# Schedule constants for the turn of each block's own first-half layer-1 piece in the hand-synchronised DLRM tower

A Trainium2 kernel in raw Bass, reviewed for correctness before it was run.

## The reference

~~~python
import numpy as np
import jax
import jax.numpy as jnp
def _softmax(x, axis=-1):
    return jax.nn.softmax(x, axis=axis)
def _gelu(x):
    return jax.nn.gelu(x, approximate=True)
def _silu(x):
    return jax.nn.silu(x)
def _sigmoid(x):
    return jax.nn.sigmoid(x)
def _layernorm(x, axis=-1, eps=1e-05):
    m = jnp.mean(x, axis=axis, keepdims=True)
    v = jnp.var(x, axis=axis, keepdims=True)
    return (x - m) / jnp.sqrt(v + eps)
def _scatter_add(tgt, idx, src, axis=0):
    return tgt.at[idx].add(src)
def _segment_sum(src, seg, n):
    return jax.ops.segment_sum(src, seg, n)
kernel_name = 'mk_dlrm_tower_d1_rec_r8_a443b3'
def setup_inputs(seed: int=0):
    np.random.seed(seed)
    _w = jnp.asarray
    def _rec_inputs():
        import jax
        import jax.numpy as jnp
        _tk = jax.random.key(seed)
        dense_ctx = jax.random.normal(jax.random.fold_in(_tk, 190), (512, 16), jnp.float32)
        ids = jnp.stack([jax.random.randint(jax.random.fold_in(_tk, 200 + f), (512,), 0, v, jnp.int32) for f, v in enumerate([1250, 1250, 1250, 1250, 1250, 1250, 12500, 1000, 1250, 1250, 1250, 1000, 12500, 1000, 1000, 1250, 12500, 1000, 12500, 12500, 1250, 1250, 1250, 1000, 1000, 1000, 1250, 1000, 1000, 1000, 12500, 1250])], axis=1)
        tbl_0 = 0.05 * jax.random.normal(jax.random.fold_in(_tk, 500 + 0), (1250, 256), jnp.float32)
        tbl_1 = 0.05 * jax.random.normal(jax.random.fold_in(_tk, 500 + 1), (1250, 256), jnp.float32)
        tbl_2 = 0.05 * jax.random.normal(jax.random.fold_in(_tk, 500 + 2), (1250, 256), jnp.float32)
        tbl_3 = 0.05 * jax.random.normal(jax.random.fold_in(_tk, 500 + 3), (1250, 256), jnp.float32)
        tbl_4 = 0.05 * jax.random.normal(jax.random.fold_in(_tk, 500 + 4), (1250, 256), jnp.float32)
        tbl_5 = 0.05 * jax.random.normal(jax.random.fold_in(_tk, 500 + 5), (1250, 256), jnp.float32)
        tbl_6 = 0.05 * jax.random.normal(jax.random.fold_in(_tk, 500 + 6), (12500, 256), jnp.float32)
        tbl_7 = 0.05 * jax.random.normal(jax.random.fold_in(_tk, 500 + 7), (1000, 256), jnp.float32)
        tbl_8 = 0.05 * jax.random.normal(jax.random.fold_in(_tk, 500 + 8), (1250, 256), jnp.float32)
        tbl_9 = 0.05 * jax.random.normal(jax.random.fold_in(_tk, 500 + 9), (1250, 256), jnp.float32)
        tbl_10 = 0.05 * jax.random.normal(jax.random.fold_in(_tk, 500 + 10), (1250, 256), jnp.float32)
        tbl_11 = 0.05 * jax.random.normal(jax.random.fold_in(_tk, 500 + 11), (1000, 256), jnp.float32)
        tbl_12 = 0.05 * jax.random.normal(jax.random.fold_in(_tk, 500 + 12), (12500, 256), jnp.float32)
        tbl_13 = 0.05 * jax.random.normal(jax.random.fold_in(_tk, 500 + 13), (1000, 256), jnp.float32)
        tbl_14 = 0.05 * jax.random.normal(jax.random.fold_in(_tk, 500 + 14), (1000, 256), jnp.float32)
        tbl_15 = 0.05 * jax.random.normal(jax.random.fold_in(_tk, 500 + 15), (1250, 256), jnp.float32)
        tbl_16 = 0.05 * jax.random.normal(jax.random.fold_in(_tk, 500 + 16), (12500, 256), jnp.float32)
        tbl_17 = 0.05 * jax.random.normal(jax.random.fold_in(_tk, 500 + 17), (1000, 256), jnp.float32)
        tbl_18 = 0.05 * jax.random.normal(jax.random.fold_in(_tk, 500 + 18), (12500, 256), jnp.float32)
        tbl_19 = 0.05 * jax.random.normal(jax.random.fold_in(_tk, 500 + 19), (12500, 256), jnp.float32)
        tbl_20 = 0.05 * jax.random.normal(jax.random.fold_in(_tk, 500 + 20), (1250, 256), jnp.float32)
        tbl_21 = 0.05 * jax.random.normal(jax.random.fold_in(_tk, 500 + 21), (1250, 256), jnp.float32)
        tbl_22 = 0.05 * jax.random.normal(jax.random.fold_in(_tk, 500 + 22), (1250, 256), jnp.float32)
        tbl_23 = 0.05 * jax.random.normal(jax.random.fold_in(_tk, 500 + 23), (1000, 256), jnp.float32)
        tbl_24 = 0.05 * jax.random.normal(jax.random.fold_in(_tk, 500 + 24), (1000, 256), jnp.float32)
        tbl_25 = 0.05 * jax.random.normal(jax.random.fold_in(_tk, 500 + 25), (1000, 256), jnp.float32)
        tbl_26 = 0.05 * jax.random.normal(jax.random.fold_in(_tk, 500 + 26), (1250, 256), jnp.float32)
        tbl_27 = 0.05 * jax.random.normal(jax.random.fold_in(_tk, 500 + 27), (1000, 256), jnp.float32)
        tbl_28 = 0.05 * jax.random.normal(jax.random.fold_in(_tk, 500 + 28), (1000, 256), jnp.float32)
        tbl_29 = 0.05 * jax.random.normal(jax.random.fold_in(_tk, 500 + 29), (1000, 256), jnp.float32)
        tbl_30 = 0.05 * jax.random.normal(jax.random.fold_in(_tk, 500 + 30), (12500, 256), jnp.float32)
        tbl_31 = 0.05 * jax.random.normal(jax.random.fold_in(_tk, 500 + 31), (1250, 256), jnp.float32)
        _rk = jax.random.fold_in(_tk, 7)
        W_top1 = 0.0441942 * jax.random.normal(jax.random.fold_in(_tk, 801), (512, 512), jnp.float32)
        W_top2 = 0.0441942 * jax.random.normal(jax.random.fold_in(_tk, 802), (512, 256), jnp.float32)
        W_top3 = 0.0625 * jax.random.normal(jax.random.fold_in(_tk, 803), (256, 1), jnp.float32)
        b_top1 = jnp.zeros((512,), jnp.float32)
        b_top2 = jnp.zeros((256,), jnp.float32)
        return (dense_ctx, ids, tbl_0, tbl_1, tbl_2, tbl_3, tbl_4, tbl_5, tbl_6, tbl_7, tbl_8, tbl_9, tbl_10, tbl_11, tbl_12, tbl_13, tbl_14, tbl_15, tbl_16, tbl_17, tbl_18, tbl_19, tbl_20, tbl_21, tbl_22, tbl_23, tbl_24, tbl_25, tbl_26, tbl_27, tbl_28, tbl_29, tbl_30, tbl_31, W_top1, b_top1, W_top2, b_top2, W_top3)
    dense_ctx, ids, tbl_0, tbl_1, tbl_2, tbl_3, tbl_4, tbl_5, tbl_6, tbl_7, tbl_8, tbl_9, tbl_10, tbl_11, tbl_12, tbl_13, tbl_14, tbl_15, tbl_16, tbl_17, tbl_18, tbl_19, tbl_20, tbl_21, tbl_22, tbl_23, tbl_24, tbl_25, tbl_26, tbl_27, tbl_28, tbl_29, tbl_30, tbl_31, W_top1, b_top1, W_top2, b_top2, W_top3 = _rec_inputs()
    def _L0_rec_setup():
        import jax, jax.numpy as jnp
        import numpy as np
        B, N, D = (1024, 32, 256)
        key = jax.random.key(seed)
        x = jax.random.normal(key, (B, N, D), dtype=jnp.float32)
        return {'x': x}
    _L0_rec_all = _L0_rec_setup()
    _L0_rec_in = {k: v for k, v in _L0_rec_all.items() if k in ()}
    del _L0_rec_all
    return {'dense_ctx': dense_ctx, 'ids': ids, 'tbl_0': tbl_0, 'tbl_1': tbl_1, 'tbl_2': tbl_2, 'tbl_3': tbl_3, 'tbl_4': tbl_4, 'tbl_5': tbl_5, 'tbl_6': tbl_6, 'tbl_7': tbl_7, 'tbl_8': tbl_8, 'tbl_9': tbl_9, 'tbl_10': tbl_10, 'tbl_11': tbl_11, 'tbl_12': tbl_12, 'tbl_13': tbl_13, 'tbl_14': tbl_14, 'tbl_15': tbl_15, 'tbl_16': tbl_16, 'tbl_17': tbl_17, 'tbl_18': tbl_18, 'tbl_19': tbl_19, 'tbl_20': tbl_20, 'tbl_21': tbl_21, 'tbl_22': tbl_22, 'tbl_23': tbl_23, 'tbl_24': tbl_24, 'tbl_25': tbl_25, 'tbl_26': tbl_26, 'tbl_27': tbl_27, 'tbl_28': tbl_28, 'tbl_29': tbl_29, 'tbl_30': tbl_30, 'tbl_31': tbl_31, 'W_top1': W_top1, 'b_top1': b_top1, 'W_top2': W_top2, 'b_top2': b_top2, 'W_top3': W_top3}
def reference(dense_ctx, ids, tbl_0, tbl_1, tbl_2, tbl_3, tbl_4, tbl_5, tbl_6, tbl_7, tbl_8, tbl_9, tbl_10, tbl_11, tbl_12, tbl_13, tbl_14, tbl_15, tbl_16, tbl_17, tbl_18, tbl_19, tbl_20, tbl_21, tbl_22, tbl_23, tbl_24, tbl_25, tbl_26, tbl_27, tbl_28, tbl_29, tbl_30, tbl_31, W_top1, b_top1, W_top2, b_top2, W_top3):
    import jax
    import jax.numpy as jnp
    def _L0_rec_ref(x):
        import jax, jax.numpy as jnp
        import numpy as np
        B, N, D = (1024, 32, 256)
        b, n, d = x.shape
        iu, ju = jnp.triu_indices(n, k=1)
        dots = jnp.einsum('bnd,bmd->bnm', x, x)
        return dots[:, iu, ju]
    e = jnp.stack([tbl_0[ids[:, 0]], tbl_1[ids[:, 1]], tbl_2[ids[:, 2]], tbl_3[ids[:, 3]], tbl_4[ids[:, 4]], tbl_5[ids[:, 5]], tbl_6[ids[:, 6]], tbl_7[ids[:, 7]], tbl_8[ids[:, 8]], tbl_9[ids[:, 9]], tbl_10[ids[:, 10]], tbl_11[ids[:, 11]], tbl_12[ids[:, 12]], tbl_13[ids[:, 13]], tbl_14[ids[:, 14]], tbl_15[ids[:, 15]], tbl_16[ids[:, 16]], tbl_17[ids[:, 17]], tbl_18[ids[:, 18]], tbl_19[ids[:, 19]], tbl_20[ids[:, 20]], tbl_21[ids[:, 21]], tbl_22[ids[:, 22]], tbl_23[ids[:, 23]], tbl_24[ids[:, 24]], tbl_25[ids[:, 25]], tbl_26[ids[:, 26]], tbl_27[ids[:, 27]], tbl_28[ids[:, 28]], tbl_29[ids[:, 29]], tbl_30[ids[:, 30]], tbl_31[ids[:, 31]]], axis=1)
    z = _L0_rec_ref(e)
    z = z.reshape(z.shape[0], -1)
    h = jnp.concatenate([z, dense_ctx], axis=1)
    h = jnp.maximum(h @ W_top1 + b_top1, 0.0)
    h = jnp.maximum(h @ W_top2 + b_top2, 0.0)
    y = h @ W_top3
    return y
_drawn_inputs = setup_inputs
def setup_inputs(seed=0):
    import zlib
    import numpy as np
    out = dict(_drawn_inputs(seed))
    spreads = {'b_top1': (0.0, 0.1), 'b_top2': (0.0, 0.1)}
    factors = {}
    for name, (base, spread) in spreads.items():
        noise = np.random.default_rng([zlib.crc32(name.encode()), seed]).standard_normal(out[name].shape)
        drawn = base * np.exp(spread * noise) if base else spread * noise
        out[name] = jnp.asarray(drawn.astype(out[name].dtype))
    for name, factor in factors.items():
        out[name] = (out[name] * factor).astype(out[name].dtype)
    return out
~~~

## The kernel before

This version passed the check below.

~~~python
from contextlib import ExitStack
import concourse.bass as bass
from concourse import mybir
F32 = mybir.dt.float32
I32 = mybir.dt.int32
ALU = mybir.AluOpType
ACT = mybir.ActivationFunctionType
P = 128
BATCH = 512
FIELDS = 32
DIM = 256
DENSE = 16
HID1 = 512
HID2 = 256
KC = DIM // P
SPG = P // FIELDS
GPQ = 8
QS = GPQ * SPG
QUARTERS = 4
BLOCK = QUARTERS * QS
BLOCKS = BATCH // BLOCK
GROUPS = BATCH // SPG
SLOTS = QUARTERS * GPQ
PPQ = GPQ // 2
PAIRS = QUARTERS * PPQ
JQ = P // FIELDS
JJ = FIELDS // JQ
N1 = HID1 // P
N2 = HID2 // P
WARM = 10
NEXT_L1, NEXT_TURN, L2, L3 = 1, 3, 4, 6
OWN_L1, OWN_TURN = 9, 11
LAST_L1, LAST_TURN = 13, 14
LAST_PIECES = 2 * (BLOCKS - 1)
EARLY = BLOCK - QS
TU = HID2 // SPG
def dlrm_tower(nc, ids, tables, dense, w1, w2, b2, w3, tail, out):
    ctx = ExitStack()
    with ctx:
        def sb(name, shape, dt=F32):
            return ctx.enter_context(nc.sbuf_tensor(name, shape, dt))
        def ps(name, shape):
            return ctx.enter_context(nc.psum_tensor(name, shape, F32))
        def sem(name):
            return ctx.enter_context(nc.semaphore(name))
        ids_sb = sb("ids_sb", [P, GROUPS + 1], I32)
        row_idx = sb("row_idx", [P, GROUPS], I32)
        idx_now = sb("idx_now", [P, SLOTS], I32)
        ident = sb("ident", [P, P])
        rows = sb("rows", [P, SLOTS, DIM])
        e_t = sb("e_t", [P, 2, 2, KC, P])
        z = sb("z", [P, JJ, BLOCK])
        dense_sb = sb("dense_sb", [FIELDS, BATCH])
        w1_sb = sb("w1_sb", [P, JJ, HID1])
        w2_sb = sb("w2_sb", [P, N1, HID2])
        w3_sb = sb("w3_sb", [P, N2])
        b2_sb = sb("b2_sb", [P, N2])
        h1_s = sb("h1_s", [P, HID1 // 2])
        h1 = sb("h1", [P, N1, BLOCK])
        h2 = sb("h2", [P, N2, BLOCK])
        y_sb = sb("y_sb", [1, BATCH])
        tail_sb = sb("tail_sb", [P, HID2 + 2 * QS + TU])
        b2_row = tail_sb[:, 0:HID2]
        one_row = tail_sb[:, HID2:HID2 + QS]
        tile_sum = tail_sb[:, HID2 + QS:HID2 + 2 * QS]
        w3_tile = tail_sb[:, HID2 + 2 * QS:]
        h2_w3 = sb("h2_w3", [P, TU])
        y_part = sb("y_part", [P, 1])
        t_ps = ps("t_ps", [P, 2, 2, KC, P])
        g_ps = ps("g_ps", [P, 2, GPQ, P])
        dve_ps = ps("dve_ps", [P, 512])
        act_ps = ps("act_ps", [P, 512])
        h1_acc = dve_ps[:, 0:HID1 // 2]
        turned_acc = act_ps[:, 0:HID1 // 2]
        h2_acc = [ps_[:, HID1 // 2:][:, :BLOCK] for ps_ in (dve_ps, act_ps)]
        y_acc = dve_ps[0:1, HID1 // 2 + BLOCK:][:, :BLOCK]
        h2_early = [g_ps[:, 0, n * GPQ // 2, 0:EARLY] for n in range(2)]
        y_early = g_ps[0:1, 0, 1, 0:EARLY]
        h2_last = t_ps[:, 0, 0, 0, 0:TU]
        y_last = t_ps[0:1, 1, 0, 0, 0:QS]
        ids_loaded = sem("ids_loaded")
        idx_first = sem("idx_first")
        idx_all = sem("idx_all")
        slots_free = [sem(f"slots_free{q}") for q in range(QUARTERS)]
        ident_zeroed = sem("ident_zeroed")
        ident_ready = sem("ident_ready")
        dense_loaded = sem("dense_loaded")
        w1_loaded = sem("w1_loaded")
        top_loaded = sem("top_loaded")
        gathered = [sem(f"gathered{s}") for s in range(SLOTS)]
        transposed = sem("transposed")
        e_dve = sem("e_dve")
        e_act = sem("e_act")
        grams = sem("grams")
        z_dve = sem("z_dve")
        z_act = sem("z_act")
        mm1 = sem("mm1")
        relu1 = sem("relu1")
        turned = sem("turned")
        h1_kept = sem("h1_kept")
        mm2 = sem("mm2")
        h2_dve = sem("h2_dve")
        h2_act = sem("h2_act")
        mm3 = sem("mm3")
        y_ready = sem("y_ready")
        e_last = sem("e_last")
        grams_half = sem("grams_half")
        mm2_early = sem("mm2_early")
        h2_early_dve = sem("h2_early_dve")
        h2_early_act = sem("h2_early_act")
        mm3_early = sem("mm3_early")
        y_early_ready = sem("y_early_ready")
        mm2_last = sem("mm2_last")
        y_part_ready = sem("y_part_ready")
        stored = sem("stored")
        block = ctx.enter_context(nc.Block())
        @block.sync
        def _(sp):
            sp.dma_start(ids_sb[:], ids).then_inc(ids_loaded, 16)
            sp.dma_start(dense_sb[:], dense).then_inc(dense_loaded, 16)
            for jj in range(JJ):
                sp.wait_ge(gathered[jj], 16)
                sp.dma_start(w1_sb[:, jj], w1[:, jj]).then_inc(w1_loaded, 16)
            for dst, src in ((w2_sb, w2), (b2_sb, b2), (w3_sb, w3), (tail_sb, tail)):
                sp.dma_start(dst[:], src).then_inc(top_loaded, 16)
            sp.wait_ge(y_early_ready, 1)
            sp.wait_ge(y_ready, BLOCKS)
            sp.dma_start(out, y_sb[:]).then_inc(stored, 16)
            sp.wait_ge(stored, 16)
        @block.gpsimd
        def _(pool):
            nc.gpsimd.memset(ident[:], 0.0).then_inc(ident_zeroed, 1)
            pool.wait_ge(ident_zeroed, 1)
            nc.gpsimd.affine_select(out=ident[:], in_=ident[:], compare_op=ALU.not_equal, fill=1.0,
                                    base=0, pattern=[[-1, P]], channel_multiplier=1).then_inc(ident_ready, 1)
            pool.wait_ge(idx_first, 1)
            def gather(s):
                nc.gpsimd.indirect_dma_start(
                    out=rows[:, s, :], out_offset=None, in_=tables,
                    in_offset=bass.IndirectOffsetOnAxis(ap=idx_now[:, s:s + 1], axis=0),
                ).then_inc(gathered[s], 16)
            for s in range(SLOTS):
                gather(s)
            with pool.Fori(1, BLOCKS) as b:
                for s in range(SLOTS):
                    if s % GPQ == 0:
                        pool.wait_ge(idx_first, 1)
                        pool.wait_ge(slots_free[s // GPQ], b)
                    gather(s)
        @block.tensor
        def _(pe):
            def transpose_group(b, s, pair):
                pe.wait_ge(gathered[s], 16 * (b + 1))
                for i in range(KC):
                    last = nc.tensor.transpose(t_ps[:, pair, s % 2, i], rows[:, s, i * P:(i + 1) * P], ident[:])
                return last
            def transpose_pair(b, k):
                transpose_group(b, 2 * k, k % 2)
                transpose_group(b, 2 * k + 1, k % 2).then_inc(transposed, 1)
            def tiled_gram(s, pair):
                acc = g_ps[:, s // GPQ % 2, s % GPQ]
                for i in range(KC):
                    e = e_t[:, pair, s % 2, i]
                    for q in range(SPG):
                        lane = slice(q * FIELDS, (q + 1) * FIELDS)
                        last = nc.tensor.matmul(acc[lane, lane], e[:, lane], e[:, lane],
                                                start=(i == 0), stop=(i == KC - 1))
                return last
            def gram_pair(b, k, first=False, tiled=False):
                pe.wait_ge(e_act if k % 2 else e_dve, b * (PAIRS // 2) + k // 2 + 1)
                quarter = k // PPQ
                if k % PPQ == 0 and not (first and quarter < 2):
                    pe.wait_ge(z_dve, b * QUARTERS + quarter - 1)
                    pe.wait_ge(z_act, b * QUARTERS + quarter - 1)
                for s in (2 * k, 2 * k + 1):
                    if tiled:
                        last = tiled_gram(s, k % 2)
                        continue
                    for i in range(KC):
                        e = e_t[:, k % 2, s % 2, i]
                        last = nc.tensor.matmul(g_ps[:, quarter % 2, s % GPQ], e, e,
                                                start=(i == 0), stop=(i == KC - 1))
                if k % PPQ == PPQ - 1:
                    last.then_inc(grams, 1)
                elif tiled and k == PAIRS - 3:
                    last.then_inc(grams_half, 1)
            def layer1(tiles, at, samples):
                units = HID1 // tiles
                for jj in range(JJ):
                    for t in range(tiles):
                        last = nc.tensor.matmul(h1_acc[t * samples:(t + 1) * samples, 0:units],
                                                z[:, jj, at:at + samples],
                                                w1_sb[:, jj, t * units:(t + 1) * units],
                                                start=(jj == 0), stop=(jj == JJ - 1))
                last.then_inc(mm1, 1)
            def piece(b, half):
                pe.wait_ge(z_dve, QUARTERS * b + 2 * (half + 1))
                pe.wait_ge(z_act, QUARTERS * b + 2 * (half + 1))
                layer1(2, half * 2 * QS, 2 * QS)
            def quarter_piece(q):
                pe.wait_ge(z_dve, QUARTERS * (BLOCKS - 1) + q + 1)
                pe.wait_ge(z_act, QUARTERS * (BLOCKS - 1) + q + 1)
                layer1(SPG, q * QS, QS)
            def turn(p, first=False, units=HID1 // 2):
                pe.wait_ge(relu1, p + 1)
                if not first:
                    pe.wait_ge(h1_kept, p)
                for u in range(0, units, P):
                    last = nc.tensor.transpose(turned_acc[:, u:u + P], h1_s[:, u:u + P], ident[:])
                last.then_inc(turned, 1)
            def layer2():
                for n in range(N2):
                    for i in range(N1):
                        last = nc.tensor.matmul(h2_acc[n], w2_sb[:, i, n * P:(n + 1) * P], h1[:, i],
                                                start=(i == 0), stop=(i == N1 - 1))
                last.then_inc(mm2, 1)
            def layer3(b):
                pe.wait_ge(h2_dve, b + 1)
                pe.wait_ge(h2_act, b + 1)
                for i in range(N2):
                    last = nc.tensor.matmul(y_acc, w3_sb[:, i:i + 1], h2[:, i],
                                            start=(i == 0), stop=(i == N2 - 1))
                last.then_inc(mm3, 1)
            def network(b, k, first=False):
                if not first:
                    if k == NEXT_L1:
                        piece(b - 1, 1)
                    elif k == NEXT_TURN:
                        turn(2 * b - 1)
                    elif k == L2:
                        pe.wait_ge(h1_kept, 2 * b)
                        layer2()
                    elif k == L3:
                        layer3(b - 1)
                if k == OWN_L1:
                    if not first:
                        pe.wait_ge(y_ready, b)
                    piece(b, 0)
                elif k == OWN_TURN:
                    turn(2 * b, first)
            def layer2_early(n, parts):
                for i in parts:
                    last = nc.tensor.matmul(h2_early[n], w2_sb[:, i, n * P:(n + 1) * P], h1[:, i, 0:EARLY],
                                            start=(i == 0), stop=(i == N1 - 1))
                if i == N1 - 1:
                    last.then_inc(mm2_early, 1)
            def layer2_last():
                for t in range(SPG):
                    nc.tensor.matmul(h2_last[t * QS:(t + 1) * QS], one_row, b2_row[:, t * TU:(t + 1) * TU],
                                     start=True, stop=False)
                for i in range(N1):
                    for t in range(SPG):
                        last = nc.tensor.matmul(h2_last[t * QS:(t + 1) * QS], h1[:, i, EARLY:],
                                                w2_sb[:, i, t * TU:(t + 1) * TU], start=False, stop=(i == N1 - 1))
                last.then_inc(mm2_last, 1)
            def turn_quarter(q):
                pe.wait_ge(relu1_quarter, q + 1)
                if q > 0:
                    pe.wait_ge(h1_kept, q)
                nc.tensor.transpose(turned_acc, h1_s[:], ident[:]).then_inc(turned, 1)
            pe.wait_ge(ident_ready, 1)
            for _ in range(WARM):
                nc.tensor.matmul(dve_ps[:, 0:P], ident[:], ident[:], start=True, stop=True)
            for k in range(PAIRS):
                transpose_pair(0, k)
                if k > 0:
                    gram_pair(0, k - 1, first=True)
                if k == OWN_L1:
                    pe.wait_ge(w1_loaded, 16 * JJ)
                network(0, k, first=True)
            pe.wait_ge(top_loaded, 16 * 4)
            with pe.Fori(1, BLOCKS - 1) as b:
                for k in range(PAIRS):
                    transpose_pair(b, k)
                    gram_pair(b, k - 1) if k else gram_pair(b - 1, PAIRS - 1)
                    network(b, k)
            last_b = BLOCKS - 1
            for k in range(PAIRS - 1):
                transpose_pair(last_b, k)
                gram_pair(last_b, k - 1, tiled=k > 8) if k else gram_pair(last_b - 1, PAIRS - 1)
                network(last_b, k)
                if k == LAST_L1:
                    quarter_piece(QUARTERS - 2)
                elif k == LAST_TURN:
                    turn(LAST_PIECES + 1, units=P)
            transpose_group(last_b, SLOTS - 2, 1).then_inc(transposed, 1)
            gram_pair(last_b, PAIRS - 2, tiled=True)
            transpose_group(last_b, SLOTS - 1, 0).then_inc(transposed, 1)
            pe.wait_ge(e_act, BLOCKS * PAIRS // 2)
            tiled_gram(SLOTS - 2, 1)
            pe.wait_ge(e_last, 1)
            tiled_gram(SLOTS - 1, 0).then_inc(grams, 1)
            pe.wait_ge(h1_kept, LAST_PIECES + 2)
            layer2_early(0, range(N1))
            quarter_piece(QUARTERS - 1)
            layer2_early(1, range(N1 // 2))
            turn(LAST_PIECES + 2, units=P)
            layer2_early(1, range(N1 // 2, N1))
            pe.wait_ge(h1_kept, LAST_PIECES + 3)
            layer2_last()
            pe.wait_ge(h2_early_dve, 1)
            pe.wait_ge(h2_early_act, 1)
            for i in range(N2):
                last = nc.tensor.matmul(y_early, w3_sb[:, i:i + 1], h2[:, i, 0:EARLY],
                                        start=(i == 0), stop=(i == N2 - 1))
            last.then_inc(mm3_early, 1)
            pe.wait_ge(y_part_ready, 1)
            nc.tensor.matmul(y_last, y_part[:], tile_sum, start=True, stop=True).then_inc(mm3, 1)
        def move(copy, quarter, sample_quads, groups=range(GPQ)):
            for sq in sample_quads:
                for jq in range(JQ):
                    lo = 1 if jq == 0 else 0
                    col = FIELDS * sq + JJ * jq
                    src = g_ps[FIELDS * sq:FIELDS * (sq + 1), quarter % 2, groups[0]:groups[-1] + 1, col + lo:col + JJ]
                    at = quarter * QS + sq * GPQ
                    dst = z[FIELDS * jq:FIELDS * (jq + 1), lo:JJ, at + groups[0]:at + groups[-1] + 1]
                    last = copy(dst.rearrange("p j g -> p g j"), src)
            return last
        @block.vector
        def _(dve):
            dve.wait_ge(ids_loaded, 16)
            for dst, n, done in ((idx_now, SLOTS, idx_first), (row_idx, GROUPS, idx_all)):
                nc.vector.tensor_tensor(dst[:], ids_sb[:, 0:n], ids_sb[:, GROUPS:].to_broadcast([P, n]),
                                        ALU.add).then_inc(done, 1)
            def copy_pair(b, k):
                dve.wait_ge(transposed, b * PAIRS + k + 1)
                nc.vector.tensor_copy(e_t[:, k % 2], t_ps[:, k % 2]).then_inc(e_dve, 1)
            def move_quarter(b, q):
                dve.wait_ge(grams, b * QUARTERS + q + 1)
                move(nc.vector.tensor_copy, q, range(SPG // 2)).then_inc(z_dve, 1)
            def relu_h1(p, units=HID1 // 2):
                dve.wait_ge(mm1, p + 1)
                nc.vector.tensor_scalar(h1_s[:, 0:units], h1_acc[:, 0:units], 0.0, None, ALU.max).then_inc(relu1, 1)
            def relu2(b):
                dve.wait_ge(mm2, b + 1)
                nc.vector.tensor_scalar(h2[:, 0], h2_acc[0], b2_sb[:, 0:1], 0.0,
                                        ALU.add, ALU.max).then_inc(h2_dve, 1)
            def keep_y(b):
                dve.wait_ge(mm3, b + 1)
                nc.vector.tensor_copy(y_sb[:, bass.ds(b * BLOCK, BLOCK)], y_acc).then_inc(y_ready, 1)
            def run(b, first=False, is_last=False):
                for k in range(0, PAIRS, 2):
                    copy_pair(b, k)
                    if k % PPQ == 0:
                        if k > 0:
                            move_quarter(b, k // PPQ - 1)
                        elif not first:
                            move_quarter(b - 1, QUARTERS - 1)
                    if not first:
                        if NEXT_L1 // 2 == k // 2:
                            relu_h1(2 * b - 1)
                        elif L2 // 2 == k // 2:
                            relu2(b - 1)
                        elif L3 // 2 == k // 2:
                            keep_y(b - 1)
                    if OWN_L1 // 2 == k // 2:
                        relu_h1(2 * b)
                    elif is_last and LAST_L1 // 2 == k // 2:
                        relu_h1(LAST_PIECES + 1, P)
                    elif is_last and k == PAIRS - 2:
                        dve.wait_ge(grams_half, 1)
                        move(nc.vector.tensor_copy, QUARTERS - 1, range(SPG // 2), range(GPQ // 2))
            run(0, first=True)
            dve.wait_ge(top_loaded, 16 * 4)
            with dve.Fori(1, BLOCKS - 1) as b:
                run(b)
            run(BLOCKS - 1, is_last=True)
            dve.wait_ge(transposed, BLOCKS * PAIRS + 1)
            nc.vector.tensor_copy(e_t[:, 0, 1], t_ps[:, 0, 1]).then_inc(e_last, 1)
            dve.wait_ge(grams, BLOCKS * QUARTERS)
            move(nc.vector.tensor_copy, QUARTERS - 1, range(SPG // 2), range(GPQ // 2, GPQ)).then_inc(z_dve, 1)
            dve.wait_ge(mm2_early, 1)
            nc.vector.tensor_scalar(h2[:, 0, 0:EARLY], h2_early[0], b2_sb[:, 0:1], 0.0,
                                    ALU.add, ALU.max).then_inc(h2_early_dve, 1)
            relu_h1(LAST_PIECES + 2, P)
            dve.wait_ge(mm2_last, 1)
            nc.vector.scalar_tensor_tensor(out=h2_w3[:], in0=h2_last, scalar=0.0, in1=w3_tile, op0=ALU.max,
                                           op1=ALU.mult, accum_out=y_part[:]).then_inc(y_part_ready, 1)
            dve.wait_ge(mm3, BLOCKS)
            nc.vector.tensor_copy(y_sb[:, BATCH - QS:], y_last).then_inc(y_ready, 1)
        @block.scalar
        def _(act):
            def copy_pair(b, k):
                act.wait_ge(transposed, b * PAIRS + k + 1)
                nc.scalar.copy(e_t[:, k % 2], t_ps[:, k % 2]).then_inc(e_act, 1)
            def move_quarter(b, q):
                act.wait_ge(grams, b * QUARTERS + q + 1)
                nc.scalar.copy(z[0:FIELDS, 0, q * QS:(q + 1) * QS],
                               dense_sb[:, bass.ds(b * BLOCK + q * QS, QS)])
                move(nc.scalar.copy, q, range(SPG // 2, SPG)).then_inc(z_act, 1)
            def relu2(b):
                act.wait_ge(mm2, b + 1)
                nc.scalar.activation(h2[:, 1], h2_acc[1], ACT.Relu, bias=b2_sb[:, 1:2]).then_inc(h2_act, 1)
            def keep_h1(p, at, samples, tiles):
                act.wait_ge(turned, p + 1)
                turns = N1 // tiles
                src = turned_acc[:, 0:turns * P].rearrange("p (u t s) -> p t u s", u=turns, t=tiles)
                dst = h1[:, :, at:at + samples].rearrange("p (t u) s -> p t u s", u=turns)
                for u in range(turns):
                    last = nc.scalar.copy(dst[:, :, u], src[:, :, u])
                last.then_inc(h1_kept, 1)
            def keep_piece(b, half):
                keep_h1(2 * b + half, half * 2 * QS, 2 * QS, 2)
            def refresh(b, q):
                nc.scalar.copy(idx_now[:, q * GPQ:(q + 1) * GPQ],
                               row_idx[:, bass.ds((b + 1) * SLOTS + q * GPQ, GPQ)]).then_inc(slots_free[q], 1)
            def run(b, first=False, is_last=False):
                for k in range(1, PAIRS, 2):
                    if is_last and k == PAIRS - 1:
                        keep_h1(LAST_PIECES + 1, (QUARTERS - 2) * QS, QS, SPG)
                        act.wait_ge(grams_half, 1)
                        nc.scalar.copy(z[0:FIELDS, 0, EARLY:], dense_sb[:, BATCH - QS:])
                        move(nc.scalar.copy, QUARTERS - 1, range(SPG // 2, SPG), range(GPQ // 2))
                        act.wait_ge(transposed, BLOCKS * PAIRS)
                        nc.scalar.copy(e_t[:, 1, 0], t_ps[:, 1, 0]).then_inc(e_act, 1)
                        continue
                    if k % PPQ == 1:
                        if k > PPQ:
                            move_quarter(b, k // PPQ - 1)
                        elif not first:
                            move_quarter(b - 1, QUARTERS - 1)
                    if k == L2 + 1 and not first:
                        relu2(b - 1)
                    copy_pair(b, k)
                    if k % PPQ == PPQ - 1 and not is_last:
                        refresh(b, k // PPQ)
                    if k == NEXT_TURN and not first:
                        keep_piece(b - 1, 1)
                    elif k == OWN_TURN:
                        keep_piece(b, 0)
            act.wait_ge(dense_loaded, 16)
            act.wait_ge(idx_all, 1)
            run(0, first=True)
            act.wait_ge(top_loaded, 16 * 4)
            with act.Fori(1, BLOCKS - 1) as b:
                run(b)
            run(BLOCKS - 1, is_last=True)
            act.wait_ge(grams, BLOCKS * QUARTERS)
            move(nc.scalar.copy, QUARTERS - 1, range(SPG // 2, SPG), range(GPQ // 2, GPQ)).then_inc(z_act, 1)
            keep_h1(LAST_PIECES + 2, EARLY, QS, SPG)
            act.wait_ge(mm2_early, 2)
            nc.scalar.activation(h2[:, 1, 0:EARLY], h2_early[1], ACT.Relu, bias=b2_sb[:, 1:2]
                                 ).then_inc(h2_early_act, 1)
            act.wait_ge(mm3_early, 1)
            nc.scalar.copy(y_sb[:, BATCH - BLOCK:BATCH - QS], y_early).then_inc(y_early_ready, 1)
def kernel(**inputs):
    import numpy as np
    import concourse.bacc as bacc
    from concourse.bass_utils import run_bass_kernel_spmd
    tables = [np.asarray(inputs[f"tbl_{f}"]) for f in range(FIELDS)]
    starts = np.concatenate([[0], np.cumsum([t.shape[0] for t in tables])[:-1]]).astype(np.int32)
    ids = np.asarray(inputs["ids"]).reshape(BATCH // QS, SPG, GPQ, FIELDS).transpose(1, 3, 0, 2)
    ids = np.concatenate([ids.reshape(P, GROUPS), np.tile(starts, SPG).reshape(P, 1)], axis=1)
    w1 = np.asarray(inputs["W_top1"])
    pairs = FIELDS * (FIELDS - 1) // 2
    first, second = np.triu_indices(FIELDS, k=1)
    w1_z = np.zeros((JQ, FIELDS, JJ, HID1), w1.dtype)
    w1_z[second // JJ, first, second % JJ] = w1[:pairs]
    w1_z[0, :DENSE, 0] = w1[pairs:]
    w1_z[0, DENSE, 0] = np.asarray(inputs["b_top1"])
    dense = np.zeros((FIELDS, BATCH), np.asarray(inputs["dense_ctx"]).dtype)
    dense[:DENSE] = np.asarray(inputs["dense_ctx"]).T
    dense[DENSE] = 1.0
    b2, w3 = np.asarray(inputs["b_top2"]), np.asarray(inputs["W_top3"])
    tail = np.zeros((P, HID2 + 2 * QS + TU), w1.dtype)
    tail[0, :HID2] = b2
    tail[0, HID2:HID2 + QS] = 1.0
    tail[:, HID2 + QS:HID2 + 2 * QS] = np.tile(np.eye(QS), (SPG, 1))
    tail[:, HID2 + 2 * QS:] = np.repeat(w3.reshape(SPG, TU), QS, axis=0)
    arrays = {
        "ids": ids,
        "tables": np.concatenate(tables, axis=0),
        "dense": dense,
        "w1": w1_z.reshape(P, JJ, HID1),
        "w2": np.ascontiguousarray(np.asarray(inputs["W_top2"]).reshape(N1, P, HID2).transpose(1, 0, 2)),
        "b2": np.ascontiguousarray(b2.reshape(N2, P).T),
        "w3": np.ascontiguousarray(w3.reshape(N2, P).T),
        "tail": tail,
    }
    nc = bacc.Bacc("TRN2", target_bir_lowering=False, num_devices=1)
    args = [nc.dram_tensor(name, a.shape, mybir.dt.from_np(a.dtype), kind="ExternalInput").ap()
            for name, a in arrays.items()]
    out = nc.dram_tensor("y", (1, BATCH), F32, kind="ExternalOutput").ap()
    dlrm_tower(nc, *args, out)
    result = run_bass_kernel_spmd(nc, [arrays], core_ids=[0])
    return result.results[0]["y"].reshape(BATCH, 1)
~~~

## The change

The kernel gathers embedding rows, forms pairwise dot products and runs a three-layer top network, with five engines coordinated by explicit semaphores. The network work of each 128-sample block is slotted between the sixteen transpose/gram pair steps of that block and the next. This revision moves the turn (transpose back to unit-major layout) of a block's first layer-1 half one pair step earlier. It should then follow the layer-1 matmuls directly, so that `h1` is ready sooner.

~~~diff
--- before.py
+++ after.py
@@ -28,9 +28,9 @@
 N1 = HID1 // P
 N2 = HID2 // P
 WARM = 10
 NEXT_L1, NEXT_TURN, L2, L3 = 1, 3, 4, 6
-OWN_L1, OWN_TURN = 9, 11
+OWN_L1, OWN_TURN = 9, 10
 LAST_L1, LAST_TURN = 13, 14
 LAST_PIECES = 2 * (BLOCKS - 1)
 EARLY = BLOCK - QS
 TU = HID2 // SPG
~~~

## The check

The check is the build for the chip, then a run in the instruction-level simulator with its race detector on. The run must end, and the outputs must be finite and agree with the reference within bounds. The ways it can end:

A. it passes
B. a data race: two accesses to the same memory (SBUF, PSUM or DRAM) that nothing orders, a PSUM bank conflict among them
C. a semaphore race: a wait that different increments can meet, or an increment or clear that is not ordered with a wait and can change what the wait sees
D. deadlock or hang: instructions wait on each other for ever, whether the build finds the cycle, the simulator stops, or the run times out
E. NaN or inf turns up in an output or on the way
F. wrong values: finite, but they differ from the reference by more than the check allows
G. a read of memory that was never written or still holds another tile's data, or an access out of bounds
H. the build refuses the kernel: no space, an operand or instruction that the hardware rules do not allow, or a check of the builder such as low-precision accumulation
I. the chip stops the program with an error

## The review, before the run

Sizes: `SPG`=4, `QS`=32, `BLOCK`=128, `BLOCKS`=4, `PAIRS`=16, `PPQ`=4. The only edit is `OWN_TURN` from 11 to 10. Two engines read that name, so both uses need tracing.

**PE use.** `network` runs for every k from 0 to 15 (0 to 14 in the last block). `elif k == OWN_TURN: turn(2 * b, first)` therefore now fires at k=10.
- `turn(0, first=True)` waits for `relu1` ≥ 1. DVE's `relu_h1(2 * b)` sits in its k=8 step, because `OWN_L1 // 2 == k // 2` gives 4.
- That relu waits for `mm1` ≥ 1, which `piece(0, 0)` produces at PE k=9. The piece needs `z_dve` and `z_act` ≥ 2, which come from DVE's k=8 step and ACT's k=9 step.
- No cycle arises here. The transpose runs and `turned` becomes 1.

**ACT use.** `run` iterates `for k in range(1, PAIRS, 2)`, so k takes only 1, 3, 5, …, 15. The consumer is `elif k == OWN_TURN: keep_piece(b, 0)`, an exact equality. With `OWN_TURN`=10 it never holds, whereas 11 did. DVE's tests divide by 2 and tolerate either parity; this one does not. ACT therefore emits no `keep_piece(b, 0)` in any block, and the increments of `h1_kept` for even pieces disappear. This is the place that deserves the least trust.

**Consequence in block 1, with counts.**
- PE k=1: `piece(0, 1)` needs z counts of 4. DVE at k=0 and ACT at k=1 run `move_quarter(0, 3)`, so it proceeds and `mm1`=2.
- DVE k=0: `relu_h1(1)` raises `relu1` to 2.
- PE k=3: `transpose_pair(1, 3)` raises `transposed` to 20, then `gram_pair(1, 2)` runs. `turn(1)` passes `relu1` ≥ 2 and reaches `pe.wait_ge(h1_kept, p)` with p=1. `h1_kept` is 0.
- ACT k=3: `copy_pair(1, 3)` is satisfied by `transposed`=20, and `refresh(1, 0)` runs. `keep_piece(0, 1)` then calls `keep_h1(1, …)`, which waits for `turned` ≥ 2. `turned` is 1, and only PE's `turn(1)` can raise it.

PE waits for ACT's `h1_kept`, and ACT waits for PE's `turned`. No other line increments either semaphore. DVE stops at `copy_pair(1, 4)`, needing `transposed` ≥ 21. The pool engine gathers quarter 0 for block 2, then stops at `slots_free[1]` ≥ 2. SP stops at `y_early_ready`. All five engines are blocked.

**Could something else fail first?**
- `h1` columns 0 to 63 are now never written, so `layer2` would read unwritten memory. It sits at k=4 behind `pe.wait_ge(h1_kept, 2 * b)`, after the stuck k=3, so it is not reached.
- `h1_acc`: `piece(0, 1)` overwrites it after PE has passed `relu1` ≥ 1 in `turn(0)`, so DVE's read is finished.
- `h1_s`: DVE rewrites it after `mm1` ≥ 2, which PE signals after the transpose that read it.
- `turned_acc`: only `turn(0)` writes it before the stall, and ACT has issued no `relu2` on that bank yet, so there is no bank conflict.
- `rows` quarter 0 is regathered for block 2 only after `slots_free[0]` ≥ 2. ACT raises that after waiting for `transposed` ≥ 20, so the PE reads are complete.
- `e_t`, `t_ps`, `g_ps` and the gather counts `16 * (b + 1)` are unchanged from the passing version.
- Build: only a step number changes, with no new shape, dtype or allocation. The unused `turn_quarter` names an undefined semaphore but is never called.
- Numerics: no output is ever stored, so no values are compared.

Chances: A 1%, B 1%, C 1%, D 95%, E 0%, F 0%, G 1%, H 1%, I 0%.

Forecast: D

## The result

The version deadlocked.

~~~text
DeadlockException: Deadlock detected!
simulate(): machine quiescent with 43 timeline(s) still parked — deadlock:
  core 0 I-1341: parked on SemWait { wait: SyncWait { sync_type: semaphore, id: 144, ant_name: Some("transposed"), wait_mode: sem_ge_reg, wait_value: None, wait_reg: Some("DVE_tmp_1338") }, receive_overhead_ns: 7 }
  core 0 I-1611: parked on SemWait { wait: SyncWait { sync_type: semaphore, id: 152, ant_name: Some("turned"), wait_mode: sem_ge_reg, wait_value: None, wait_reg: Some("Activation_tmp_1608") }, receive_overhead_ns: 8 }
  core 0 I-1612: parked on DeviceAcquire { device: Engine { engine: Activation, component: WAIT_STAGE }, role: OTHER, parts: DeviceParts { mask: 65535, mode: 0 } }
  core 0 I-1829: parked on DeviceAcquire { device: Engine { engine: DVE, component: WAIT_STAGE }, role: OTHER, parts: DeviceParts { mask: 65535, mode: 0 } }
  core 0 I-1836: parked on DeviceAcquire { device: Engine { engine: Activation, component: WAIT_STAGE }, role: OTHER, parts: DeviceParts { mask: 65535, mode: 0 } }
  core 0 I-216: parked on SemWait { wait: SyncWait { sync_type: semaphore, id: 104, ant_name: Some("slots_free1"), wait_mode: sem_ge_reg, wait_value: None, wait_reg: Some("Pool_Pool___fori_182_i_snap_185") }, receive_overhead_ns: 8 }
  core 0 I-603: parked on DeviceAcquire { device: Engine { engine: PE, component: WAIT_STAGE }, role: OTHER, parts: DeviceParts { mask: 65535, mode: 0 } }
  core 0 I-603: parked on SemWait { wait: SyncWait { sync_type: semaphore, id: 153, ant_name: Some("h1_kept"), wait_mode: sem_ge_reg, wait_value: None, wait_reg: Some("PE_tmp_600") }, receive_overhead_ns: 29 }
  core 0 I-604: parked on DeviceAcquire { device: Engine { engine: PE, component: WAIT_STAGE }, role: OTHER, parts: DeviceParts { mask: 65535, mode: 0 } }
  core 0 I-606: parked on DeviceAcquire { device: Engine { engine: PE, component: WAIT_STAGE }, role: OTHER, parts: DeviceParts { mask: 65535, mode: 0 } }
  core 0 I-607: parked on DeviceAcquire { device: Engine { engine: PE, component: WAIT_STAGE }, role: OTHER, parts: DeviceParts { mask: 65535, mode: 0 } }
  core 0 I-609: parked on DeviceAcquire { device: Engine { engine: PE, component: WAIT_STAGE }, role: OTHER, parts: DeviceParts { mask: 65535, mode: 0 } }
  core 0 I-610: parked on DeviceAcquire { device: Engine { engine: PE, component: WAIT_STAGE }, role: OTHER, parts: DeviceParts { mask: 65535, mode: 0 } }
  core 0 I-612: parked on DeviceAcquire { device: Engine { engine: PE, component: WAIT_STAGE }, role: OTHER, parts: DeviceParts { mask: 65535, mode: 0 } }
[cut]
~~~

## The repair

A later version passed the same check. Against the failing version:

~~~diff
--- before.py
+++ after.py
@@ -29,7 +29,7 @@
 N2 = HID2 // P
 WARM = 10
 NEXT_L1, NEXT_TURN, L2, L3 = 1, 3, 4, 6
-OWN_L1, OWN_TURN = 9, 10
+OWN_L1, OWN_TURN = 9, 11
 LAST_L1, LAST_TURN = 13, 14
 LAST_PIECES = 2 * (BLOCKS - 1)
 EARLY = BLOCK - QS
@@ -277,7 +277,7 @@
             last_b = BLOCKS - 1
             for k in range(PAIRS - 1):
                 transpose_pair(last_b, k)
-                gram_pair(last_b, k - 1, tiled=k > 8) if k else gram_pair(last_b - 1, PAIRS - 1)
+                gram_pair(last_b, k - 1, tiled=(k < 8 or k > 8)) if k else gram_pair(last_b - 1, PAIRS - 1)
                 network(last_b, k)
                 if k == LAST_L1:
                     quarter_piece(QUARTERS - 2)
~~~

## Which parts matter

Each of these was run through the same check:

- only the part of the repair at lines 32 to 32 (from `OWN_L1, OWN_TURN = 9, 10`) of the failing version: passed the check
- only the part of the repair at lines 280 to 280 (from `gram_pair(last_b, k - 1, tiled=k > 8) if k else gram_pair(last_b - 1, `) of the failing version: deadlocked, as before

## Why

The fault is the new value in `OWN_L1, OWN_TURN = 9, 10`. Two engines use `OWN_TURN`, and they visit different values of k.

- PE calls `network` at every k it steps through, odd and even (0 to 15, or 0 to 14 in the last block). Its `elif k == OWN_TURN: turn(2 * b, first)` therefore fires at k=10, so the transpose is still issued and `turned` still rises.
- ACT iterates `for k in range(1, PAIRS, 2)`, which gives only odd k. Its partner line, `elif k == OWN_TURN: keep_piece(b, 0)`, is an exact test and is never true for 10.

`keep_piece(b, 0)` is therefore never emitted in any block. Pieces 0, 2, 4 and 6 each lose their `last.then_inc(h1_kept, 1)`.

Block 0, by count:
- On ACT, the `NEXT_TURN` branch needs `not first`, so it does nothing, and the `OWN_TURN` branch is dead. `h1_kept` stays 0.
- On PE, `turn(0, first=True)` skips the `h1_kept` wait and completes. `turned` is 1.

First trip of the loop, b=1:
- PE at k=3 runs `transpose_pair(1, 3)`, bringing `transposed` to 16 + 4 = 20. It then enters `turn(2 * b - 1)`, that is `turn(1)`. `relu1` is already 2, from DVE's `relu_h1(1)` at k=0.
- The next wait is `pe.wait_ge(h1_kept, p)` with p=1. It stands before the transposes that end in `last.then_inc(turned, 1)`.
- ACT at k=3 runs `copy_pair(1, 3)`, then `refresh(1, 0)`, then `keep_piece(0, 1)`. Inside `keep_h1`, `act.wait_ge(turned, p + 1)` asks for 2 and stands before the copies that end in `last.then_inc(h1_kept, 1)`.

PE waits for an increment that ACT can give only after its own wait, and ACT waits for one that PE can give only after its own wait. In the version before, ACT's block-0 step k=11 had already raised `h1_kept` to 1, so PE went through.

The tool's message fits this:
- One PE wait is on `h1_kept` and one Activation wait is on `turned`.
- DVE is parked on `transposed`. Its `copy_pair(1, 4)` needs 21 and the count is 20.
- Pool is parked on `slots_free1`. `refresh(1, 0)` raised `slots_free[0]` to 2, so Pool's second trip gets past quarter 0 and stops at quarter 1, where the count is 1.

The DVE and Pool waits are consequences, not causes.

Of the repair, the part at line 32 removes the fault. It sets `OWN_TURN` back to 11, an odd k that ACT visits, and so restores `keep_piece(b, 0)` and its increment. That part alone passed. It cures the fault rather than silencing the check: the copy into `h1` returns with the increment, and without it `layer2` would have had nothing in the first half of `h1`.

The part at line 280, `tiled=(k < 8 or k > 8)`, only changes which grams in the last block use the tiled form. The last block is never reached here. That part alone deadlocked as before, so it has nothing to do with the fault.

Keeping 10 and making ACT test `OWN_TURN // 2 == k // 2`, as DVE does for its steps, would place `keep_piece(b, 0)` at ACT's k=11. That was not run.

The evidence leaves some things open. The message is cut and gives register names instead of wait values, so the trip and the value 1 come from counting the code. No run shows whether turning at k=10 would save time.

## On a chip

Very likely it would hang there too: the two waits stand in the emitted instruction streams, the `h1_kept` increment of piece 0 is absent from them, and every increment of either semaphore still to come stands behind one of the two waits. The Trainium skill's page on debugging hangs lists an unsatisfiable set of semaphore waits as a cause of kernel hangs; a run on the chip is not shown.

## The review in hindsight

The review was right in both cause and letter. The deciding step was to look up every reader of `OWN_TURN` and compare the set of k each engine visits. It set `for k in range(1, PAIRS, 2)` against the exact test `elif k == OWN_TURN: keep_piece(b, 0)`, and noted that DVE's halved tests tolerate either parity.

It then followed the lost increment to the first wait that needs it, `pe.wait_ge(h1_kept, p)` in `turn(1)`, with `h1_kept` at 0 and `turned` at 1. From the same counts it predicted DVE's stop on `transposed` and Pool's stop on `slots_free[1]`, and both appear in the message.

It also saw that half of `h1` is never written. It put that read behind the stuck wait, which kept it from choosing the unwritten-memory case. No real flaw shows in the steps that led to the forecast.

## What to carry to other kernels

When a schedule constant moves, find every engine that reads it and list the loop values each engine visits. An exact comparison in a loop with stride 2 drops its body when the constant moves to the parity that the loop does not visit; here the build raised no error over it. Then count the increments that vanished against the next wait on that semaphore: here the producing engine still ran its half, and the deadlock came from the consumer's half, which was never emitted.
